# A change to a kernel

A Trainium2 kernel in raw Bass. Each change is traced through the code before it is run; then its result is given, and at the end why.

## The inputs

From the reference program:

~~~python
kernel_name = 'mk_decoder_preln_d1_seqx_r4_f0cea7'
~~~

The reference program's inputs, by name, type and shape:

~~~text
x: float32 [4, 1024, 256]
ctx_768: float32 [4, 77, 192]
L0_attn_W_in: float32 [1088, 256]
L0_attn_dw_weight: float32 [512, 4]
L0_attn_dw_bias: float32 [512]
L0_attn_W_bc: float32 [4096, 512]
L0_attn_W_out: float32 [256, 512]
L0_attn_skip: float32 [512]
L0_attn_A_log: float32 [32, 32]
L0_attn_dt_bias: float32 [32]
L0_xattn_wq: float32 [256, 256]
L0_xattn_bq: float32 [256]
L0_xattn_wk: float32 [192, 256]
L0_xattn_bk: float32 [256]
L0_xattn_wv: float32 [192, 256]
L0_xattn_bv: float32 [256]
L0_xattn_wo: float32 [256, 256]
L0_xattn_bo: float32 [256]
L0_ffn_sW1: float32 [1, 256, 1024]
L0_ffn_sb1: float32 [1, 1024]
L0_ffn_sW2: float32 [1, 1024, 256]
L0_ffn_sb2: float32 [1, 256]
L0_ffn_rW1: float32 [15, 256, 512]
L0_ffn_rb1: float32 [15, 512]
L0_ffn_rW2: float32 [15, 512, 256]
L0_ffn_rb2: float32 [15, 256]
L0_ffn_gW: float32 [256, 15]
L0_ffn_gb: float32 [15]
~~~

## The kernel

This version passes the check below. Parts that the changes do not touch are left out, as marked.

~~~python
from contextlib import ExitStack
import numpy as np
import concourse.bass as bass
from concourse import mybir
F32 = mybir.dt.float32
I32 = mybir.dt.int32
ALU = mybir.AluOpType
ACT = mybir.ActivationFunctionType
AX = mybir.AxisListType
P = 128
B, T, DM = 4, 1024, 256
NTOK = B * T
DI, H, N, DH = 512, 32, 32, 16
KCONV = 4
L = 64
CH = 4
UT = CH * L
NU = NTOK // UT
# ... lines 19 to 27 left out
        self.sem, self.per = sem, per
    def wait(self, eng, u, k):
        eng.wait_ge(self.sem, k if u is None else u * self.per + k)
def constants():
    c = {}
    c["ident"] = np.eye(P, dtype=np.float32)
# ... lines 34 to 37 left out
    r = np.ones((P, UT), np.float32)
# ... lines 39 to 41 left out
    c["parity"] = np.stack([par == 0, par == 1], 1).astype(np.float32)
    c["pick"] = np.tile(((np.arange(P) % 32)[:, None, None] == np.arange(4)[None, :, None]).astype(np.float32),
                        (1, 1, SK))
    c["onesz"] = np.tile((np.arange(32)[None] // DQ == np.arange(2)[:, None]).astype(np.float32)[None], (SK, 1, 1))
    c["onesrow"] = np.ones((1, P), np.float32)
    c["allones"] = np.ones((P, P), np.float32)
# ... lines 48 to 59 left out
PRING = [("xT", 0), ("xT", 1)] + [("val", m) for m in range(4)] + [("par",)]
PRING += [("gate", m) for m in range(4)] + [("vt", b) for b in range(B)]
PIDX = {k: i for i, k in enumerate(PRING)}
assert len(PRING) % PBANKS == 0
def projections(nc, d, x, st, wbc):
    with ExitStack() as ctx:
        def sb(name, shape, dt=F32):
            return ctx.enter_context(nc.sbuf_tensor("p_" + name, shape, dt))
        def ps(name, shape):
            return ctx.enter_context(nc.psum_tensor("pp_" + name, shape, F32))
        def sem(name):
            return ctx.enter_context(nc.semaphore("p_" + name))
        ident = sb("ident", [P, P])
# ... lines 73 to 91 left out
        NW = 4
        init_ready = sem("init_ready")
        x_in = sem("x_in")
# ... lines 95 to 110 left out
        for i in range(4):
            emptied |= {("xT", i): (xnt_ready, i + 1), ("val", i): (vraw_ready, i + 1),
# ... lines 113 to 119 left out
        def _(sp):
            sp.dma_start(xt[:], x.rearrange("(n p) m -> p n m", p=P)).then_inc(x_in, 16)
            for dst, src in ((ident[:], d["ident"]), (win[:], d["W_in"].rearrange("(k p) o -> p k o", p=P)),
# ... lines 123 to 149 left out
        def _(pe):
            pe.wait_ge(w_loaded, 16 * NW)
            def body(u, par, i):
# ... lines 153 to 162 left out
                for k in range(2):
                    o = put(("xT", k))
                    for a in range(PA):
                        mm = pe.transpose(o[:, a * P:(a + 1) * P], xn[:, par, a, k * P:(k + 1) * P], ident[:])
# ... lines 167 to 185 left out
                for b in range(B):
                    o = put(("vt", b))
                    for k in range(4):
                        mm = pe.transpose(o[:, k * P:(k + 1) * P],
                                          valt[:, par, k, :].rearrange("p (t b) -> p t b", b=B)[:, :, b], ident[:])
# ... lines 191 to 193 left out
        def _(act):
            act.wait_ge(stats_ready, 1)
            nc.scalar.activation(std[:], mv[:, :, 1], ACT.Sqrt, bias=epsln[:, 0:1]).then_inc(std_ready, 1)
            act.wait_ge(w_loaded, 16 * NW)
# ... lines 198 to 202 left out
            def body(u, par, i):
# ... lines 204 to 207 left out
                for k in range(2):
                    o = take(("xT", k))
# ... lines 210 to 232 left out
        def _(dve):
# ... lines 234 to 237 left out
            dve.wait_ge(x_in, 16)
# ... lines 239 to 248 left out
            dve.wait_ge(w_loaded, 16 * NW)
            dve.wait_ge(init_ready, 1)
            def body(u, par, i):
# ... lines 252 to 257 left out
                for a in range(PA):
                    n = bass.ds(u + a * NPASS, 1)
                    ins = V.tensor_scalar(xn[:, par, a, :], xt[:, n, :].rearrange("p a m -> p (a m)"),
                                          mv[:, n, 0:1].rearrange("p a m -> p (a m)"), rstd[:, n],
                                          ALU.subtract, ALU.mult)
                ins.then_inc(xn_ready.sem, 1)
                for k in range(4):
                    vraw_ready.wait(dve, u, k + 1)
                    link(V.tensor_copy(vraw[:, par, k, 0:PAD], vraw[:, 1 - par, k, PT:PT + PAD]))
                    link(V.tensor_scalar(cv[:, k, :], vraw[:, par, k, PAD:], convw[:, k, 3:4], convb[:, k:k + 1],
                                         ALU.mult, ALU.add))
                    for q in range(3):
                        ins = V.scalar_tensor_tensor(cv[:, k, :], vraw[:, par, k, q * B:q * B + PT],
                                                     convw[:, k, q:q + 1], cv[:, k, :], ALU.mult, ALU.add)
# ... lines 272 to 276 left out
def parameters(nc, d, st):
    with ExitStack() as ctx:
        def sb(name, shape):
            return ctx.enter_context(nc.sbuf_tensor("q_" + name, shape, F32))
        def sem(name):
            return ctx.enter_context(nc.semaphore("q_" + name))
# ... lines 283 to 286 left out
        ones = sb("ones", [P, L])
# ... lines 288 to 298 left out
        def _(sp):
# ... lines 300 to 302 left out
            for n, q in enumerate((1, 5, 2, 3, 4, 0)):
# ... lines 304 to 314 left out
        def _(dve):
# ... lines 316 to 325 left out
            V.memset(ones[:], 1.0)
# ... lines 327 to 332 left out
            link(V.tensor_scalar(yv[:], ey, 1.0 / 7, None, ALU.mult))
            for cst in (-1.0 / 6, 1.0 / 5, -1.0 / 4, 1.0 / 3, -1.0 / 2, 1.0):
                link(V.scalar_tensor_tensor(yv[:], yv[:], cst, ey, ALU.add, ALU.mult))
            V.tensor_scalar(dt, yv[:], DT_MIN, DT_MAX, ALU.max, ALU.min).then_inc(q_ready, 1)
            dve.wait_ge(q_ready, 1)
            link(V.tensor_scalar(th, th, 0.25, 0.25, ALU.mult, ALU.add))
            link(V.tensor_tensor(yv[:], dt, th, ALU.mult))
            link(V.tensor_scalar(qa[:], yv[:], 1.0, None, ALU.add))
            for c in range(UQ):
                for b in range(B):
                    ins = V.tensor_tensor_scan(by_chunk(qi[:])[:, c, :, b], by_chunk(qa[:])[:, c, :, b], ones[:], 1.0,
                                               ALU.mult, ALU.mult)
# ... lines 345 to 348 left out
            V.tensor_tensor(by_batch(q6[:, 5, :]), by_chunk(dt), by_chunk(qp[:]), ALU.mult).then_inc(q_ready, 1)
            V.reciprocal(q6[:, 2, :], qi[:]).then_inc(q_ready, 1)
            dve.wait_ge(q_ready, 3)
            V.tensor_tensor(by_batch(q6[:, 3, :]), by_chunk(dt), by_chunk(q6[:, 2, :]), ALU.mult).then_inc(q_ready, 1)
            dve.wait_ge(q_ready, 4)
            V.tensor_tensor(by_chunk(q6[:, 4, :]), by_batch(q6[:, 5, :]), by_batch(q6[:, 3, :]), ALU.mult) \
                .then_inc(q_ready, 1)
            V.tensor_tensor(q6[:, 0, :], dt, qp[:], ALU.mult).then_inc(q_ready, 1)
GP = G // 2
def mixer(nc, d, st, wbc, x, x1):
    with ExitStack() as ctx:
        def sb(name, shape, dt=F32):
            return ctx.enter_context(nc.sbuf_tensor(name, shape, dt))
        def ps(name, shape):
            return ctx.enter_context(nc.psum_tensor(name, shape, F32))
        def sem(name):
            return ctx.enter_context(nc.semaphore(name))
        ident = sb("ident", [P, P])
# ... lines 367 to 403 left out
        NW = 7
        set_ready = sem("set_ready")
# ... lines 406 to 412 left out
        x_in = sem("x_in")
# ... lines 414 to 445 left out
        x1v = x1.rearrange("(q r u s) m -> u r s q m", q=2, r=2, s=L)
        block = ctx.enter_context(nc.Block())
        @block.sync
        def _(sp):
            def heads(v, j):
                return v.rearrange("(g j) t -> j g t", j=J)[j].unsqueeze(0).broadcast_to([N, G, v.shape[-1]])
            def load_coefs(u):
                for j in range(J):
                    for i, q in enumerate((5, 3)):
# ... lines 455 to 470 left out
            def load_x(u):
                for r in range(2):
                    sp.dma_start(xs[L * r:L * r + L], xv[u, r]).then_inc(x_in, 16)
            def store_x(u):
                sp.wait_ge(x1_ready, u + 1)
                for r in range(2):
                    sp.dma_start(x1v[u, r], xs[L * r:L * r + L]).then_inc(x_out, 16)
# ... lines 478 to 496 left out
            for dst, src in (
                    (nega[:], d["A_states"]), (sel[:], d["sel"]), (ident[:], d["ident"]), (causal[:], d["causal"]),
# ... lines 499 to 504 left out
            sp.wait_ge(set_ready, 2)
# ... lines 506 to 513 left out
            for u in range(NU):
                n0 = GP * u
                more = u + 1 < NU
# ... lines 517 to 520 left out
                if more:
# ... lines 522 to 524 left out
                if more:
# ... lines 526 to 534 left out
                if more:
# ... lines 536 to 544 left out
                if more:
# ... lines 546 to 554 left out
        def _(pe):
            pe.wait_ge(w_loaded, 16 * NW)
            pe.wait_ge(set_ready, 2)
# ... lines 558 to 582 left out
            def inputs_turned(u, gp):
# ... lines 584 to 587 left out
                for v in range(2):
                    for b in range(B):
                        mm = pe.transpose(kp[:, v, b * P:(b + 1) * P],
                                          turns(bc[:, gp, v].rearrange("p i t -> p (i t)"))[:, :, b], ident[:])
# ... lines 592 to 655 left out
            for u in range(NU):
                for gp in range(GP):
                    un, gn = (u, GP - 1) if gp == 0 else (u + 1, gp - 1)
                    more = un < NU
                    inputs_turned(u, gp)
                    if more:
# ... lines 662 to 667 left out
                    if more:
# ... lines 669 to 673 left out
                    if more:
# ... lines 675 to 678 left out
        def _(act):
            act.wait_ge(w_loaded, 16 * NW)
            act.wait_ge(set_ready, 2)
            nc.scalar.activation(amat[:], nega[:], ACT.Exp).then_inc(set_ready, 1)
            act.wait_ge(set_ready, 3)
            nc.scalar.mul(nega[:], amat[:], -1.0).then_inc(set_ready, 1)
            act.wait_ge(set_ready, 4)
# ... lines 686 to 742 left out
            for u in range(NU):
                for gp in range(GP):
                    un, gn = (u, GP - 1) if gp == 0 else (u + 1, gp - 1)
                    more = un < NU
                    inputs_turned(u, gp)
                    if more:
# ... lines 749 to 756 left out
                    if more:
# ... lines 758 to 763 left out
        def _(dve):
# ... lines 765 to 788 left out
            V.memset(one[:], 1.0).then_inc(set_ready, 1)
            V.memset(epsb[:], EPS_BC).then_inc(set_ready, 1)
            dve.wait_ge(w_loaded, 16 * NW)
            dve.wait_ge(set_ready, 4)
            last = [None, None]
            def evolve(u, t0, t1):
# ... lines 795 to 798 left out
                for t in range(t0, t1):
                    made = [None, None]
                    for h in range(2):
# ... lines 802 to 804 left out
                        made[h] = mark(V.tensor_tensor(
                            uu[:, h], phi[:, t, ::-1, :, s],
                            coef[:, :, s, t].unsqueeze(2).broadcast_to([P, 2, 2, LANES // 2]), ALU.mult))
# ... lines 808 to 816 left out
            def accumulate(u):
                for h in range(2):
                    dve.wait_ge(ln_ready, G * u + B * h + B)
                    v = pinv[:, B * h:B * h + B, :].rearrange("p g (t b) -> p (g t) b", b=B)
                    for b in range(B):
                        ins = V.tensor_tensor_scan(v[:, :, b], resetm[:], v[:, :, b], 0.0, ALU.mult, ALU.add)
                ins.then_inc(cum_ready, 1)
            def factors(n):
# ... lines 825 to 828 left out
                V.tensor_tensor(nr[:], nr[:], pq[:, u % 2, :], ALU.mult).then_inc(fac_ready, 1)
            def ends(u):
# ... lines 831 to 833 left out
                link(V.tensor_tensor(pend[:, 0], pend[:, 1], iqe[:], ALU.mult))
                link(V.tensor_tensor(em[:], phi[:, L], pend[:].unsqueeze(2).broadcast_to([P, 2, 2, LANES]), ALU.mult))
            def inputs(u, gp):
# ... lines 837 to 839 left out
                scaled = [mark(V.tensor_tensor(bc[:, gp, 0:2, i, :], bc[:, gp, 0:2, i, :], fb[:, i], ALU.mult))
# ... lines 841 to 845 left out
                for i in range(2):
                    need(scaled[i])
                    V.tensor_tensor(split(fb[:, i]), rows(1, 0, 2 * gp + i), twice(bc[:, gp, 0, i, :]), ALU.mult)
                other = [mark(V.tensor_tensor(split(m[:]), rows(0, 1, 2 * gp + i), twice(bc[:, gp, 1, i, :]), ALU.mult))
                         for i, m in enumerate((m1, m2))]
                for i, m in enumerate((m1, m2)):
# ... lines 852 to 855 left out
            def read_out(u, gp):
# ... lines 857 to 860 left out
                decayed = [mark(V.tensor_tensor(fc[:, i], fc[:, i],
                                                pinv[:, 2 * gp + i, :].unsqueeze(1).broadcast_to([P, 2, UT]), ALU.mult))
                           for i in range(2)]
                scaled = []
                for i in range(2):
                    need(decayed[i])
                    scaled.append(mark(V.tensor_tensor(bc[:, gp, 2:4, i, :], bc[:, gp, 2:4, i, :], fc[:, i], ALU.mult)))
                for i in range(2):
                    need(scaled[i])
                    V.tensor_tensor(split(fc[:, i]), rows(0, 1, 2 * gp + i), twice(bc[:, gp, 2, i, :]), ALU.mult)
                dve.wait_ge(in_ready, n + 1)
                other = [mark(V.tensor_tensor(split(m[:]), rows(1, 1, 2 * gp + i), twice(bc[:, gp, 3, i, :]), ALU.mult))
                         for i, m in enumerate((m1, m2))]
                for i, m in enumerate((m1, m2)):
# ... lines 875 to 877 left out
            def mask(u, gp):
# ... lines 879 to 882 left out
                V.tensor_tensor(km[:].rearrange("p j (b t) -> p j b t", b=B),
                                kp[:, :, 0:UT].rearrange("p j (b t) -> p j b t", b=B),
                                causal[:].unsqueeze(1).unsqueeze(1).broadcast_to([P, J, B, L]), ALU.mult) \
                    .then_inc(km_ready, 1)
            def post(u, gp, read):
# ... lines 888 to 893 left out
                V.scalar_tensor_tensor(turns(m2[:, 1, :]), turns(valt[:, u % 2, gp, :]), skip[:, gp:gp + 1],
                                       yp[:, 0:UT].rearrange("p (b t) -> p t b", b=B), ALU.mult, ALU.add)
                hcf = hc[:, gp].rearrange("p v i b e -> p (v i b e)")
                link(V.tensor_tensor(ht, hcf, yp[:, UT:2 * UT], ALU.add))
                V.tensor_tensor(sg[:, gp, :], m2[:, 1, :], sg[:, gp, :], ALU.mult)
                for r in range(2):
                    ins = V.tensor_tensor(hu[:, r].rearrange("p k (x e) -> p k x e", e=DH),
                                          ht.rearrange("p (k x e) -> p k x e", k=2, e=DH),
                                          spread(em[:, r, :, 2 * B * gp:2 * B * (gp + 1)]), ALU.mult)
                link(ins)
                V.tensor_tensor(hcf.rearrange("p (r x) -> p r x", r=2), hu[:, :, 0, :], hu[:, :, 1, :], ALU.add) \
                    .then_inc(post_ready, 1)
                dve.wait_ge(post_ready, n + 1)
            def residual(u):
                dve.wait_ge(o_full, u + 1)
                dve.wait_ge(x_in, 32 * (u + 1))
                V.tensor_tensor(xs[:], yp[:].rearrange("p (q m) -> p q m", q=2), xs[:], ALU.add).then_inc(x1_ready, 1)
            evolve(0, 0, 16)
            accumulate(0)
            evolve(0, 16, L)
            factors(0)
            factors(1)
            inputs(0, 0)
            for u in range(NU):
                n0 = GP * u
                more = u + 1 < NU
                read_out(u, 0)
                if u > 0:
                    post(u - 1, 3, n0 + 1)
                factors(n0 + 2)
                ends(u)
                inputs(u, 1)
                read_out(u, 1)
                inputs(u, 2)
                mask(u, 0)
                if u > 0:
                    residual(u - 1)
                factors(n0 + 3)
                read_out(u, 2)
                post(u, 0, n0 + 3)
                inputs(u, 3)
                mask(u, 1)
                read_out(u, 3)
                if more:
                    evolve(u + 1, 0, 16)
                    factors(n0 + 4)
                post(u, 1, n0 + 4)
                if more:
                    evolve(u + 1, 16, 28)
                mask(u, 2)
                if more:
                    evolve(u + 1, 28, 44)
                    accumulate(u + 1)
                post(u, 2, n0 + 4)
                if more:
                    factors(n0 + 5)
                    evolve(u + 1, 44, 60)
                mask(u, 3)
                if more:
                    evolve(u + 1, 60, L)
                    inputs(u + 1, 0)
            post(NU - 1, 3, GP * NU)
            residual(NU - 1)
def attention(nc, d, x, x1):
    st = {k: nc.dram_tensor(k + "_scratch", shape, dt).ap() for k, shape, dt in (
        ("raw", (2, B, H, T), F32), ("sg", (NU, P, 4, UT), F32), ("vtok", (NU, 2, L, B, DI), F32),
        ("valt", (NU, P, 4, UT), F32), ("par", (NU, 6, H, UT), F32), ("fac", (NU * GP, P, UT), F32))}
    with nc.sbuf_tensor("wbc", [P, 4, G, 4, P], F32) as wbc:
        projections(nc, d, x, st, wbc)
        parameters(nc, d, st)
        mixer(nc, d, st, wbc, x, x1)
SK, DC = 77, 192
DQ = DM // 16
XU = 512
XNU = NTOK // XU
XA = XU // P
XF = 3
def cross_ring():
# ... lines 972 to 987 stand in the diff
def cross_attention(nc, d, x1, xres):
    with ExitStack() as ctx:
        def sb(name, shape):
            return ctx.enter_context(nc.sbuf_tensor("x_" + name, shape, F32))
        def ps(name, shape):
            return ctx.enter_context(nc.psum_tensor("xp_" + name, shape, F32))
        def sem(name):
# ... lines 995 to 1015 stand in the diff
        epsln = sb("epsln", [P, 1])
        bst = sb("bst", [P, NT, 6])
        mv = sb("mv", [P, NT, 2])
        std = sb("std", [P, NT])
        rstd = sb("rstd", [P, NT])
        xn = sb("xn", [P, XA, DM])
        xnt = sb("xnt", [P, 2, XU])
        qt = sb("qt", [P, 2, 2, XU])
        mx = sb("mx", [P, XA, 4, 32])
        mt = sb("mt", [P, XU])
        pt = sb("pt", [SK, 2, 4, XU])
        rec = sb("rec", [P, XU])
        ot = sb("ot", [P, 2, XU])
        ring = ps("ring", [P, 2, 512])
        sc = ps("scores", [P, 4, 512])
# ... lines 1031 to 1039 stand in the diff
        std_ready = sem("std_ready")
        chain_ready = sem("chain_ready")
        xn_ready = sem("xn_ready")
        xnt_ready = sem("xnt_ready")
        kraw_ready = sem("kraw_ready")
        kz_ready = sem("kz_ready")
        vz_ready = sem("vz_ready")
        qt_ready = sem("qt_ready")
        s_full = sem("s_full")
        mx_ready = sem("mx_ready")
        mt_ready = sem("mt_ready")
        st_full = sem("st_full")
        pt_ready = sem("pt_ready")
        o_done = sem("o_done")
        ot_ready = sem("ot_ready")
        x2_ready = sem("x2_ready")
        emptied = {}
        for i in range(2):
            emptied |= {("kT", i): (kraw_ready, i + 1), ("v", i): (vz_ready, 4 * i + 4)}
            for u in range(XNU):
                emptied |= {("xT", u, i): (xnt_ready, 2 * u + i + 1), ("q", u, i): (qt_ready, 2 * u + i + 1),
                            ("out", u, i): (x2_ready, 2 * u + i + 1), ("mT", u): (mt_ready, u + 1)}
        x1v = x1.rearrange("(n p) m -> p n m", p=P)
        block = ctx.enter_context(nc.Block())
        @block.sync
# ... lines 1065 to 1085 stand in the diff
                    taken, k = emptied[XRING[i - 2]]
                    pe.wait_ge(taken, k)
                return ring[:, i % 2, :]
            def normed_turned(u, k):
                pe.wait_ge(xn_ready, u + 1)
                o = put(("xT", u, k))
                for a in range(XA):
                    mm = pe.transpose(o[:, a * P:(a + 1) * P], xn[:, a, k * P:(k + 1) * P], ident[:])
                mm.then_inc(ring_full, 1)
            def queries(u, m):
                pe.wait_ge(xnt_ready, 2 * u + 2)
                o = put(("q", u, m))
                for k in range(2):
                    mm = pe.matmul(o, wq[:, k, m * P:(m + 1) * P], xnt[:, k, :], start=(k == 0), stop=(k == 1))
                mm.then_inc(ring_full, 1)
            def scores(u, a):
                if a == 0:
                    pe.wait_ge(qt_ready, 2 * u + 2)
                    if u > 0:
                        pe.wait_ge(pt_ready, 16 * u)
                else:
                    pe.wait_ge(mx_ready, 4 * u + a)
                for m in range(2):
                    for r in range(4):
                        rr = slice(32 * r, 32 * r + 32)
                        mm = pe.matmul(sc[:, r, 2 * SK * m:2 * SK * (m + 1)], qt[rr, u % 2, m, a * P:(a + 1) * P],
                                       kz[rr, u // 2, m].rearrange("p q k -> p (q k)"), start=True, stop=True)
                mm.then_inc(s_full, 1)
            def largest_turned(u):
                pe.wait_ge(mx_ready, 4 * u + 4)
                o = put(("mT", u))
                for a in range(XA):
                    mm = pe.transpose(o[:, a * P:(a + 1) * P], mx[:, a].rearrange("p r e -> p (r e)"), ident[:])
                mm.then_inc(ring_full, 1)
            def keyed(u, k):
                m, par = k // 2, k % 2
                for r in range(4):
                    rr = slice(32 * r, 32 * r + 32)
                    if k > 0:
                        pe.wait_ge(pt_ready, 16 * u + 4 * (k - 1) + r + 1)
                    pe.matmul(sc[0:SK, r, :], kz[rr, u // 2, m, par, :], qt[rr, u % 2, m, :], start=True, stop=False)
                if k == 0:
                    pe.wait_ge(mt_ready, u + 1)
                for r in range(4):
                    rr = slice(32 * r, 32 * r + 32)
                    mm = pe.matmul(sc[0:SK, r, :], pick[rr, k, :], mt[rr, :], start=False, stop=True)
                mm.then_inc(st_full, 1)
            def valued(u, k):
                m, par = k // 2, k % 2
                if par == 0 and 2 * u + m > 0:
                    pe.wait_ge(ot_ready, 2 * u + m)
                pe.wait_ge(pt_ready, 16 * u + 4 * k + 4)
                for r in range(4):
                    rr = slice(32 * r, 32 * r + 32)
                    pe.matmul(op[rr, :], vz[:, u // 2, 8 * m + 2 * r + par, :], pt[:, k % 2, r, :],
                              start=(par == 0), stop=(par == 1))
                for r in range(4):
                    rr = slice(32 * r, 32 * r + 32)
                    mm = pe.matmul(sump[rr, :], onesz[:, par, :], pt[:, k % 2, r, :],
                                   start=(par == 0), stop=(par == 1))
                mm.then_inc(o_done, 1)
            def outputs(u, i):
                pe.wait_ge(ot_ready, 2 * u + 2)
                o = put(("out", u, i))
                for a in range(2):
                    c = (2 * i + a) * P
                    for m in range(2):
                        mm = pe.matmul(o[:, a * DM:(a + 1) * DM], ot[:, m, c:c + P], wo[:, m, :],
                                       start=(m == 0), stop=(m == 1))
# ... lines 1155 to 1161 stand in the diff
            for i in range(2):
                o = put(("v", i))
# ... lines 1164 to 1171 stand in the diff
            queries(0, 0)
            queries(0, 1)
# ... lines 1174 to 1206 stand in the diff
                return ring[:, i % 2, :]
            def roots(n0, n1, count):
                act.wait_ge(stat_ready, count)
                nc.scalar.activation(std[:, n0:n1], mv[:, n0:n1, 1], ACT.Sqrt, bias=epsln[:, 0:1]) \
                    .then_inc(std_ready, 1)
            def normed_turned(u, k):
                o = take(("xT", u, k))
                nc.scalar.copy(xnt[:, k, :], o).then_inc(xnt_ready, 1)
            def queries(u, m):
                o = take(("q", u, m))
                nc.scalar.activation(qt[:, u % 2, m, :], o, ACT.Identity, bias=bq[:, m:m + 1]).then_inc(qt_ready, 1)
            for m in range(2):
                o = take(("kT", m))
                nc.scalar.activation(kraw[:, m].rearrange("p b s -> p (b s)"), o[:, 0:B * SK], ACT.Identity,
                                     bias=bk[:, m:m + 1]).then_inc(kraw_ready, 1)
            for i in range(2):
                o = take(("v", i))
                for a in range(2):
                    v = o[0:SK, a * DM:(a + 1) * DM].rearrange("p (h q e) -> p h q e", q=2, e=DQ)
                    for q in range(2):
                        nc.scalar.copy(vz[:, 2 * i + a, q::2, q * DQ:(q + 1) * DQ], v[:, :, q, :]) \
                            .then_inc(vz_ready, 1)
            roots(0, XF * XA, 1)
            for k in range(2):
                normed_turned(0, k)
            for m in range(2):
                queries(0, m)
            for u in range(XNU):
                if u == 1:
                    roots(XF * XA, NT, 2)
                if u + 1 < XNU:
                    for k in range(2):
                        normed_turned(u + 1, k)
                    for m in range(2):
                        queries(u + 1, m)
                o = take(("mT", u))
                nc.scalar.mul(mt[:], o, -1.0).then_inc(mt_ready, 1)
                for k in range(4):
                    act.wait_ge(st_full, 4 * u + k + 1)
                    if 4 * u + k >= 2:
                        act.wait_ge(o_done, 4 * u + k - 1)
                    for r in range(4):
                        nc.scalar.activation(pt[:, k % 2, r, :], sc[0:SK, r, :], ACT.Exp, scale=DQ ** -0.5) \
                            .then_inc(pt_ready, 1)
        @block.vector
        def _(dve):
            V = nc.vector
            chain = [0]
            def link(ins):
                chain[0] += 1
                ins.then_inc(chain_ready, 1)
                dve.wait_ge(chain_ready, chain[0])
            V.memset(epsln[:], EPS_LN).then_inc(set_ready, 1)
# ... lines 1260 to 1271 stand in the diff
                    ins = V.bn_aggr(mv[:, n, :], bst[:, n, :])
                ins.then_inc(stat_ready, 1)
            def roots(n0, n1, count):
                dve.wait_ge(std_ready, count)
                link(V.reciprocal(rstd[:, n0:n1], std[:, n0:n1]))
            def normed(u):
                if u > 0:
                    dve.wait_ge(ring_full, XIDX[("xT", u - 1, 1)] + 1)
                for a in range(XA):
                    n = XA * u + a
                    ins = V.tensor_scalar(xn[:, a, :], xres[:, n, :], mv[:, n, 0:1], rstd[:, n:n + 1],
                                          ALU.subtract, ALU.mult)
                ins.then_inc(xn_ready, 1)
                dve.wait_ge(xn_ready, u + 1)
                xr = xres[:, XA * u:XA * u + XA, :]
                link(V.tensor_tensor(xr, xr, bob[:].unsqueeze(1).broadcast_to([P, XA, DM]), ALU.add))
            def largest(u, a):
                dve.wait_ge(s_full, 4 * u + a + 1)
                if a == 0 and u > 0:
                    dve.wait_ge(ring_full, XIDX[("mT", u - 1)] + 1)
                V.tensor_reduce(mx[:, a, :, 0:4], sc[:, :, 0:4 * SK].rearrange("p r (q k) -> p r q k", q=4),
                                AX.X, ALU.max).then_inc(mx_ready, 1)
            def divided(u, m):
                dve.wait_ge(o_done, 4 * u + 2 * m + 2)
                link(V.reciprocal(rec[:], sump[:]))
                V.tensor_tensor(ot[:, m, :], op[:], rec[:], ALU.mult).then_inc(ot_ready, 1)
            def residual(u, i):
                dve.wait_ge(ring_full, XIDX[("out", u, i)] + 1)
                n = XA * u + 2 * i
                V.tensor_tensor(xres[:, n:n + 2, :], ring[:, XIDX[("out", u, i)] % 2, :]
                                .rearrange("p (a m) -> p a m", a=2), xres[:, n:n + 2, :], ALU.add) \
                    .then_inc(x2_ready, 1)
            stats(0, XF * XA)
            dve.wait_ge(w_loaded, 16 * NW)
            roots(0, XF * XA, 1)
            normed(0)
            for m in range(2):
                dve.wait_ge(kraw_ready, m + 1)
                for par in range(2):
                    V.tensor_scalar(kz[:, :, m, par, :], kraw[:, m], parity[:, par:par + 1], None, ALU.mult) \
# ... lines 1312 to 1330 stand in the diff
            dve.wait_ge(x2_ready, 2 * XNU)
NE, TOPK, FF = 15, 3, 512
RT = 256
NRT = (TOPK * NTOK + NE * (RT - 1)) // RT
NROW = (NRT + 2) * RT
XP = 24
XW = DM + 2
NFILL = 16
ZR = NROW // P // NFILL
NACC = NTOK + RT
NB = NTOK // 512
def experts(nc, d, xres, out):
    with ExitStack() as ctx:
        def sb(name, shape, dt=F32):
            return ctx.enter_context(nc.sbuf_tensor("f_" + name, shape, dt))
        def ps(name, shape):
            return ctx.enter_context(nc.psum_tensor("fp_" + name, shape, F32))
        def sem(name):
            return ctx.enter_context(nc.semaphore("f_" + name))
        xg = nc.dram_tensor("xg_scratch", (NROW, XW), F32).ap()
        acc = nc.dram_tensor("acc_scratch", (NACC, DM), F32).ap()
        ident = sb("ident", [P, P])
        ones = sb("ones", [1, P])
        before = sb("before", [P, P])
        allones = sb("allones", [P, P])
        thr = sb("thr", [P, NTOK // RT])
        tids = sb("tids", [1, NRT + 2])
        padid = sb("padid", [P, ZR], I32)
        tokid = sb("tokid", [P, NT], I32)
        gw = sb("gw", [P, 2, NE])
        gb = sb("gb", [1, NE])
        bs1 = sb("bs1", [P, 2, 4])
        ws1 = sb("ws1", [P, 2, 2, FF])
        ws2 = sb("ws2", [P, 2, 4, DM])
        b1 = sb("b1", [P, 2, 4])
        b2 = sb("b2", [NE + 1, DM])
        w1 = sb("w1", [P, 2, 2, FF])
        w2 = sb("w2", [P, 2, 4, DM])
        epsln = sb("epsln", [P, 1])
        fill = sb("fill", [P, ZR, XW])
        bst = sb("bst", [P, NT, 6])
        mv = sb("mv", [P, NT, 2])
        std = sb("std", [P, NT])
        rstd = sb("rstd", [P, NT])
        xn = sb("xn", [P, NT, XW])
        xnt = sb("xnt", [P, 2, NTOK])
        lg = sb("lg", [P, NT, NE])
        mx = sb("mx", [P, NT])
        sm = sb("sm", [P, NT])
        pr = sb("pr", [P, NT, XP])
        top = sb("top", [P, NT, 8])
        rest = sb("rest", [P, NT, XP])
        mask = sb("mask", [P, NT, NE])
        gate = sb("gate", [P, NT, NE + 1])
        gt = sb("gt", [NE + 1, 2, 512])
        ct = sb("ct", [P, 2, NT, NE])
        off = sb("off", [P, NT + 1, NE])
        cmp_ = sb("cmp", [P, NE, NTOK // RT])
        incl = sb("incl", [P, NE + 1])
        ntl = sb("ntl", [P, NE])
        first = sb("first", [P, NE])
        sv = sb("sv", [P, NT, NE])
        s8 = sb("s8", [P, NT, 8])
        rowid = sb("rowid", [P, NT, TOPK], I32)
        eq = sb("eq", [P, NT, NE])
        gk = sb("gk", [P, TOPK, NT])
        tcmp = sb("tcmp", [1, NRT + 2, NE])
        tef = sb("tef", [1, NRT + 2])
        te = sb("te", [1, NRT + 2], I32)
        hT = sb("hT", [P, 2, 4, 512])
        xr = sb("xr", [P, 2, 2, XW])
        meta = sb("meta", [P, 2, 2, 2])
        xrt = sb("xrt", [P, 2, 2, RT])
# ... lines 1404 to 1407 left out
        NW = 11
# ... lines 1409 to 1453 left out
        def _(sp):
            for dst, src in ((ident[:], d["ident"]), (ones[:], d["onesrow"]), (before[:], d["before"]),
# ... lines 1456 to 1481 left out
            for n, nb in enumerate([*range(2, NB), 0, 1]):
                sp.wait_ge(y_used, n + 3)
                sp.dma_start(accv[:, 4 * nb:4 * nb + 4, :], xres[:, 4 * nb:4 * nb + 4, :]).then_inc(acc_in, 16)
# ... lines 1485 to 1526 left out
        def _(pe):
            pe.wait_ge(w_loaded, 16 * NW)
            for i in range(NT):
# ... lines 1530 to 1532 left out
                for k in range(2):
                    mm = pe.transpose(hp[:, i % 2, k * P:(k + 1) * P], xn[:, i, k * P:(k + 1) * P], ident[:])
                mm.then_inc(xt_full, 1)
            for i in range(NT):
# ... lines 1537 to 1540 left out
                mm = pe.matmul(o, ones[:], gb[:], start=False, stop=True)
# ... lines 1542 to 1565 left out
            def gates_turned(n, nb, bank):
                for a in range(4):
                    mm = pe.transpose(hp[0:NE + 1, bank, a * P:(a + 1) * P], gate[:, 4 * nb + a, :], ident[:])
# ... lines 1569 to 1613 left out
            def turn(par):
                for k in range(2):
                    for a in range(2):
                        mm = pe.transpose(yp[:, 2 + par, k * RT + a * P:k * RT + (a + 1) * P],
                                          xr[:, par, a, k * P:(k + 1) * P], ident[:])
# ... lines 1619 to 1642 left out
        def _(act):
            act.wait_ge(mv_ready, 1)
            nc.scalar.activation(std[:], mv[:, :, 1], ACT.Sqrt, bias=epsln[:, 0:1]).then_inc(std_ready, 1)
            act.wait_ge(w_loaded, 16 * NW)
# ... lines 1647 to 1699 left out
        def _(dve):
# ... lines 1701 to 1712 left out
            for i in range(NT):
                ins = V.bn_stats(bst[:, i, :], xres[:, i, :])
# ... lines 1715 to 1720 left out
            for i in range(NT):
                V.tensor_scalar(xn[:, i, 0:DM], xres[:, i, :], mv[:, i, 0:1], rstd[:, i:i + 1],
                                ALU.subtract, ALU.mult).then_inc(xn_ready, 1)
            dve.wait_ge(w_loaded, 16 * NW)
# ... lines 1725 to 1727 left out
            for i in range(0, NT, 4):
                ins = V.tensor_tensor(xres[:, i:i + 4, :], xres[:, i:i + 4, :], xn[:, i:i + 4, 0:DM], ALU.add)
# ... lines 1730 to 1735 left out
            def accumulate(nb):
                xr4 = xres[:, 4 * nb:4 * nb + 4, :].rearrange("p (b a) m -> p b (a m)", b=2)
# ... lines 1738 to 1743 left out
            link(V.tensor_tensor(pr[:, :, 0:NE], lg[:], per(sm[:], NE), ALU.mult))
# ... lines 1745 to 1752 left out
            V.tensor_tensor(gate[:, :, 0:NE], pr[:, :, 0:NE], mask[:], ALU.mult).then_inc(gate_ready, 1)
# ... lines 1754 to 1768 left out
            link(V.tensor_scalar(first[:], incl[:, 0:NE], float(RT), 1.0, ALU.mult, ALU.add))
            link(V.tensor_tensor(sv[:], cum, off[:, 0:NT, :], ALU.add))
            link(V.tensor_tensor(sv[:], sv[:], each(first[:], NT), ALU.add))
            link(V.tensor_tensor(sv[:], sv[:], mask[:], ALU.mult))
# ... lines 1773 to 1775 left out
            for k in range(TOPK):
                link(V.tensor_tensor(eq[:], sv[:], per(s8[:, :, k], NE), ALU.is_equal))
                link(V.tensor_tensor(eq[:], eq[:], gate[:, :, 0:NE], ALU.mult))
# ... lines 1779 to 1791 left out
            def weighted(t, par, i):
# ... lines 1793 to 1796 left out
                for a in range(2):
                    V.tensor_scalar(yr[:, par, a, :], yp[:, par, a * DM:(a + 1) * DM], meta[:, par, a, 1:2], None,
                                    ALU.mult).then_inc(yr_ready, 1)
# ... lines 1800 to 1805 left out
def program(nc, d, out):
    x1 = nc.dram_tensor("x1_scratch", (NTOK, DM), F32).ap()
    attention(nc, d, d["x"].rearrange("b t m -> (b t) m"), x1)
    with nc.sbuf_tensor("xres", [P, NT, DM], F32) as xres:
        cross_attention(nc, d, x1, xres)
        experts(nc, d, xres, out)
def layouts(inputs):
# ... lines 1813 to 1826 left out
    r["ctxT"] = np.asarray(inputs["ctx_768"]).transpose(0, 2, 1)
    for k in ("wq", "wk", "wv", "wo"):
        r[k] = inputs["L0_xattn_" + k]
    r["bv"] = np.asarray(inputs["L0_xattn_bv"])[None]
    r["bo"] = np.tile(np.asarray(inputs["L0_xattn_bo"])[None], (P, 1))
    for k in ("bq", "bk"):
# ... lines 1833 to 1856 left out
~~~

## The check

Each version is built for the chip and then run in the instruction-level simulator with its race detector on. The run must end, and the outputs must be finite and agree with the reference within bounds. A version can fail by a data race, a semaphore race, a deadlock, NaN or inf, wrong values, a read of memory that it has not written, or a refusal by the build. The simulator fills memory that was never written with NaN and refuses most reads of bytes that still belong to an earlier tile.

## Change 1, to the kernel above

~~~diff
--- before.py
+++ after.py
@@ -972,16 +972,10 @@
     tiles = [("kT", 0), ("kT", 1), ("v", 0), ("v", 1), ("xT", 0, 0), ("xT", 0, 1), ("q", 0, 0), ("q", 0, 1)]
     for u in range(XNU):
         if u + 1 < XNU:
-            tiles += [("xT", u + 1, 0), ("xT", u + 1, 1)]
+            tiles += [("xT", u + 1, 0), ("xT", u + 1, 1), ("q", u + 1, 0), ("q", u + 1, 1)]
+        tiles.append(("mT", u))
         if u > 0:
-            tiles.append(("out", u - 1, 0))
-        if u + 1 < XNU:
-            tiles.append(("q", u + 1, 0))
-        if u > 0:
-            tiles.append(("out", u - 1, 1))
-        if u + 1 < XNU:
-            tiles.append(("q", u + 1, 1))
-        tiles.append(("mT", u))
+            tiles += [("out", u - 1, 0), ("out", u - 1, 1)]
     return tiles + [("out", XNU - 1, 0), ("out", XNU - 1, 1)]
 XRING = cross_ring()
 XIDX = {k: i for i, k in enumerate(XRING)}
@@ -995,21 +989,19 @@
             return ctx.enter_context(nc.semaphore("x_" + name))
         ident = sb("ident", [P, P])
         parity = sb("parity", [P, 2])
-        ones = sb("ones", [1, P])
         wq = sb("wq", [P, 2, DM])
         wo = sb("wo", [P, 2, DM])
         wka = sb("wka", [P, DM])
         wkb = sb("wkb", [DC - P, DM])
         wva = sb("wva", [P, DM])
-        wvb = sb("wvb", [DC - P, DM])
+        wvb = sb("wvb", [DC - P + 1, DM])
         bq = sb("bq", [P, 2])
         bk = sb("bk", [P, 2])
-        bv = sb("bv", [1, DM])
         bob = sb("bob", [P, DM])
         pick = sb("pick", [P, 4, SK])
         onesz = sb("onesz", [SK, 2, 32])
         ca = sb("ca", [P, B, SK])
-        cb = sb("cb", [DC - P, B, SK])
+        cb = sb("cb", [DC - P + 1, B, SK])
         kraw = sb("kraw", [P, 2, B, SK])
         kz = sb("kz", [P, B, 2, 2, SK])
         vz = sb("vz", [SK, B, 16, 2 * DQ])
@@ -1031,9 +1023,10 @@
         op = ps("o", [P, 512])
         sump = ps("sum", [P, 512])
         w_loaded = sem("w_loaded")
-        NW = 17
+        NW = 16
         set_ready = sem("set_ready")
         x_first = sem("x_first")
+        x_next = sem("x_next")
         x_in = sem("x_in")
         ring_full = sem("ring_full")
         stat_ready = sem("stat_ready")
@@ -1065,21 +1058,22 @@
         def _(sp):
             sp.dma_start(xres[:, 0:XA, :], x1v[:, 0:XA, :]).then_inc(x_first, 16)
             for dst, src in (
-                    (ident[:], d["ident"]), (parity[:], d["parity"]), (ones[:], d["onesrow"]),
+                    (ident[:], d["ident"]), (parity[:], d["parity"]),
                     (ca[:], d["ctxT"][:, 0:P].rearrange("b p s -> p b s")),
-                    (cb[:], d["ctxT"][:, P:DC].rearrange("b p s -> p b s")),
-                    (wka[:], d["wk"][0:P]), (wkb[:], d["wk"][P:DC]), (wva[:], d["wv"][0:P]), (wvb[:], d["wv"][P:DC]),
-                    (bq[:], d["bq"]), (bk[:], d["bk"]), (bv[:], d["bv"]),
+                    (cb[0:DC - P], d["ctxT"][:, P:DC].rearrange("b p s -> p b s")),
+                    (wka[:], d["wk"][0:P]), (wkb[:], d["wk"][P:DC]), (wva[:], d["wv"][0:P]),
+                    (wvb[0:DC - P], d["wv"][P:DC]), (wvb[DC - P:], d["bv"]), (bq[:], d["bq"]), (bk[:], d["bk"]),
                     (wq[:], d["wq"].rearrange("(k p) o -> p k o", p=P)),
                     (wo[:], d["wo"].rearrange("(k p) o -> p k o", p=P)),
                     (bob[:], d["bo"]), (pick[:], d["pick"]), (onesz[:], d["onesz"])):
                 sp.dma_start(dst, src).then_inc(w_loaded, 16)
-            for u in range(1, XNU):
-                sp.dma_start(xres[:, XA * u:XA * u + XA, :], x1v[:, XA * u:XA * u + XA, :]).then_inc(x_in, 16)
-            sp.wait_ge(x_in, 16 * (XNU - 1))
+            sp.dma_start(xres[:, XA:XF * XA, :], x1v[:, XA:XF * XA, :]).then_inc(x_next, 16)
+            sp.dma_start(xres[:, XF * XA:, :], x1v[:, XF * XA:, :]).then_inc(x_in, 16)
+            sp.wait_ge(x_in, 16)
         @block.tensor
         def _(pe):
             pe.wait_ge(w_loaded, 16 * NW)
+            pe.wait_ge(set_ready, 5)
             def put(key):
                 i = XIDX[key]
                 if i >= 2:
@@ -1155,7 +1149,7 @@
                 mm.then_inc(ring_full, 1)
             for m in range(2):
                 o = put(("kT", m))
-                for k, (w, c) in enumerate(((wka, ca), (wkb, cb))):
+                for k, (w, c) in enumerate(((wka, ca), (wkb, cb[0:DC - P]))):
                     mm = pe.matmul(o[:, 0:B * SK], w[:, m * P:(m + 1) * P], c[:].rearrange("p b s -> p (b s)"),
                                    start=(k == 0), stop=(k == 1))
                 mm.then_inc(ring_full, 1)
@@ -1164,8 +1158,7 @@
                 for a in range(2):
                     b = 2 * i + a
                     pe.matmul(o[0:SK, a * DM:(a + 1) * DM], ca[:, b], wva[:], start=True, stop=False)
-                    pe.matmul(o[0:SK, a * DM:(a + 1) * DM], cb[:, b], wvb[:], start=False, stop=False)
-                    mm = pe.matmul(o[0:SK, a * DM:(a + 1) * DM], ones[:, 0:SK], bv[:], start=False, stop=True)
+                    mm = pe.matmul(o[0:SK, a * DM:(a + 1) * DM], cb[:, b], wvb[:], start=False, stop=True)
                 mm.then_inc(ring_full, 1)
             normed_turned(0, 0)
             normed_turned(0, 1)
@@ -1174,33 +1167,33 @@
             pe.wait_ge(kz_ready, 4)
             for u in range(XNU):
                 more, behind = u + 1 < XNU, u > 0
-                scores(u, 0)
-                if more:
-                    normed_turned(u + 1, 0)
-                    normed_turned(u + 1, 1)
-                scores(u, 1)
+                for a in range(2):
+                    scores(u, a)
+                    if more:
+                        normed_turned(u + 1, a)
+                for a in range(2):
+                    scores(u, 2 + a)
+                    if more:
+                        queries(u + 1, a)
+                largest_turned(u)
+                keyed(u, 0)
+                keyed(u, 1)
+                valued(u, 0)
                 if behind:
                     outputs(u - 1, 0)
-                if more:
-                    queries(u + 1, 0)
-                scores(u, 2)
+                keyed(u, 2)
+                valued(u, 1)
                 if behind:
                     outputs(u - 1, 1)
-                scores(u, 3)
-                if more:
-                    queries(u + 1, 1)
-                largest_turned(u)
-                keyed(u, 0)
-                for k in range(1, 4):
-                    keyed(u, k)
-                    valued(u, k - 1)
+                keyed(u, 3)
+                valued(u, 2)
                 valued(u, 3)
             for i in range(2):
                 outputs(XNU - 1, i)
         @block.scalar
         def _(act):
             act.wait_ge(w_loaded, 16 * NW)
-            act.wait_ge(set_ready, 4)
+            act.wait_ge(set_ready, 5)
             def take(key):
                 i = XIDX[key]
                 act.wait_ge(ring_full, i + 1)
@@ -1260,12 +1253,15 @@
             V.memset(vz[:], 0.0).then_inc(set_ready, 1)
             V.memset(mx[:], 0.0).then_inc(set_ready, 1)
             V.memset(rec[:], 0.0).then_inc(set_ready, 1)
+            V.memset(cb[DC - P:], 1.0).then_inc(set_ready, 1)
             def stats(n0, n1):
                 for n in range(n0, n1):
                     if n == 0:
                         dve.wait_ge(x_first, 16)
                     if n == XA:
-                        dve.wait_ge(x_in, 16 * (XNU - 1))
+                        dve.wait_ge(x_next, 16)
+                    if n == XF * XA:
+                        dve.wait_ge(x_in, 16)
                     ins = V.bn_stats(bst[:, n, :], xres[:, n, :])
                 link(ins)
                 for n in range(n0, n1):
@@ -1312,19 +1308,21 @@
                         .then_inc(kz_ready, 1)
             normed(1)
             for u in range(XNU):
+                for a in range(XA):
+                    largest(u, a)
                 if u > 0:
                     divided(u - 1, 1)
-                for a in range(XA):
-                    largest(u, a)
-                    if u > 0 and 1 <= a <= 2:
-                        residual(u - 1, a - 1)
                 if u == 0:
                     stats(XF * XA, NT)
                 if u == 1:
                     roots(XF * XA, NT, 2)
                 if u + 2 < XNU:
                     normed(u + 2)
+                if u > 0:
+                    residual(u - 1, 0)
                 divided(u, 0)
+                if u > 0:
+                    residual(u - 1, 1)
             divided(XNU - 1, 1)
             for i in range(2):
                 residual(XNU - 1, i)
~~~

### Trace

1. The diff, in order.
   - `cross_ring`: per u the ring becomes xT0, xT1, q0, q1 (of u+1), mT(u), out0, out1 (of u-1).
   - Buffers: `ones` and `bv` go; `wvb` and `cb` grow from 64 to 65 partitions.
   - Semaphores: `NW` goes from 17 to 16; `x_next` is new.
   - Sync: the bias row loads into `wvb[64:]`; the remaining `xres` loads become two DMAs, on `x_next` and `x_in`.
   - Tensor: a wait on `set_ready` 5; the kT loop uses `cb[0:64]`; the v loop folds the bias into K=65; the main loop is reordered, with outputs(u-1, ·) moved in among `keyed`/`valued`.
   - Scalar: `set_ready` 4 becomes 5.
   - Vector: a memset of `cb[64:]`; new stats waits; the loop order of `largest`, `divided` and `residual` changes.

2. Loads. The list is ident, parity, ca, cb, wka, wkb, wva, wvb, the bias row, bq, bk, wq, wo, bob, pick, onesz. That is 16 DMAs, so 256 equals `16 * NW`. The removed `ones` and `bv` have no printed reader left in this function.

3. The bias row. Is row 64 written before it is read? `wvb[DC - P:]` is loaded under `w_loaded`. `V.memset(cb[DC - P:], 1.0)` is the fifth `set_ready` increment, after epsln, vz, mx and rec. The tensor queue waits for 256 and for 5. The memset starts at partition 64, a quadrant start, and is disjoint from the DMA into rows 0 to 63. Both operands of the v matmul have 65 partitions, and its product adds 1.0 times the bias. The kT pair still contracts over 64 rows on both sides. The flags stay start, then stop.

4. `xres` loads. NT=32, XA=4, XF=3, XNU=8. `x_first` covers n 0..3, `x_next` 4..11, `x_in` 12..31. `stats(0, 12)` waits at n=0 and n=4; `stats(12, 32)` waits at n=12. Each semaphore has one DMA and is waited on at its full 16, so partial counts cannot mislead.

5. Ring order against issue order. At a middle u the tensor queue issues xT(u+1,0), xT(u+1,1), q(u+1,0), q(u+1,1), mT(u), out(u-1,0), out(u-1,1), which is the list exactly. At u=0 there are no outs. At u=7 only mT(7), out(6,0), out(6,1) are left, then out(7,0), out(7,1). The `ring_full` counts therefore match `XIDX`.

6. Could the ring waits deadlock?
   - xT(u+1,0) and xT(u+1,1) wait for `x2_ready` of out(u-2,0) and out(u-2,1). The vector queue reaches those residuals in its iteration u-1, the second after `divided(u-1, 0)`, which needs `o_done` 4(u-1)+2 from valued(u-1,1).
   - out(u-1,0) waits for q(u+1,1) to be emptied, and out(u-1,1) for mT(u). The scalar queue does both before its exponentials of u.
   - `mT(7)` waits for out(5,0), emptied in vector iteration 6.
   No cycle appears here.

7. Could the vector order block? `valued(u, 0)` needs `ot_ready` 2u, from `divided(u-1, 1)`. That now follows the four `largest(u, ·)`, which need only `scores(u, ·)`, issued earlier. `valued(u, 2)` needs `ot_ready` 2u+1 from `divided(u, 0)`. Before it stands `residual(u-1, 0)`, which needs out(u-1,0), issued after valued(u,0). The chain runs forward.

8. `op` and `sump` across the move. `divided(u-1, 1)` reads them later than before, but valued(u,0) still waits for `ot_ready` 2u. `valued(u, 2)` waits for 2u+1. These banks stay guarded.

9. `ot` across the move. It is `sb("ot", [P, 2, XU])`, with no parity on u. `outputs(u-1, i)` reads `ot[:, m, c:c + P]` for both m: i=0 takes columns 0..255, i=1 takes 256..511. `divided(u, 0)` overwrites `ot[:, 0, :]`, all 512 columns. What holds that write until outputs(u-1,1) has read?

10. The waits of `divided(u, 0)`, at u=1: `dve.wait_ge(o_done, 6)`, which valued(1,1) supplies, and its own chain. Earlier on the vector queue is `residual(0, 0)`, waiting on `ring_full` for out(0,0). The tensor queue order is valued(1,0), outputs(0,0), keyed(1,2), valued(1,1), outputs(0,1), keyed(1,3), valued(1,2). So outputs(0,0) is covered twice over. `outputs(0, 1)` comes after valued(1,1), the instruction whose increment releases the vector write.

11. Does another line close it? `residual(0, 1)`, which waits for `ring_full` of out(0,1), now stands after `divided(u, 0)`. In the old loop both residuals ran between `largest` calls, ahead of `divided(u, 0)`, so that wait was the guard. From the tensor side, `outputs` waits for `ot_ready` 2(u-1)+2 = 2 and for mT(1) to be emptied, both satisfied before. `ot_ready` 3 is awaited only by valued(1,2), after the read. The Trainium skill's overview page says engines are independent processors and synchronize only through semaphores; nothing here connects the two.

12. The race in full: from u=1 to u=7, after `o_done` 4u+2 the tensor engine reads `ot[:, 0, 256:512]` for tile u-1 while the vector engine runs `reciprocal` and then writes `ot[:, 0, :]` for tile u. The reciprocal takes time, so the values may often survive, but no semaphore orders the pair. `divided(u, 1)` is safe: it waits for `o_done` 4u+4, past outputs(u-1,1).

13. Remaining places. `xn`: `normed(u+2)` waits for `ring_full` of xT(u+1,1). `mx`: `largest(u, 0)` waits for mT(u-1). `pt`: the exponential k waits for `o_done` 4u+k-1. `sc`: keyed(u,0) follows the wait on `mx_ready` 4u+4. All hold.

14. Forecast. The bias fold, the loads and the ring appear sound. The moved `residual(u-1, 1)` took away the only wait that kept `divided(u, 0)` behind outputs(u-1,1). The expected first failure is an unordered read and write of `ot` in SBUF at u=1; any wrong values would follow from it.

Verdict before the run: it fails with a data race (chance of passing: 4 in 100).

### Result

The version failed with a data race.

~~~text
RaceCondition: Single-core race (core 0)
WRITE(x_ot) without proper synchronization with prior op READ(x_ot) which is PE instruction #15157, but this WRITE is only synchronized with PE instructions through #15156.
Prior Instruction I-33070 :  PE Matmult wait:S[x_mt_ready]>=2 out=[dt.float32@xp_ring_set+512:[[1024, 128], [1, 256]]] in=[dt.float32@x_wo_set:[[512, 128], [1, 256]], dt.float32@x_ot_set+256:[[1024, 128], [1, 128]]] start_tensor_calc=True stop_tensor_calc=False tile_size=(128, 128) tile_position=(0, 0) 
Current Instruction I-34487 : DVE TensorTensor wait:S[x_chain_ready]>=11 out=[dt.float32@x_ot_set:[[1024, 128], [1, 512]]] in=[dt.float32@xp_o_set:[[512, 128], [1, 512]], dt.float32@x_rec_set:[[512, 128], [1, 512]]] op=AluOpType.mult  update:S[x_ot_ready]++1
~~~

## Trying a fix

Steps 11 and 12 found this. `I-33070`, with `x_mt_ready` >= 2 and `x_ot_set+256`, opens `outputs(0, 1)`; `I-34487` is the multiply of `divided(1, 0)`. PE is ordered only through #15156. The read needs a wait before the write, as `residual(0, 1)` gave.

~~~diff
--- before.py
+++ after.py
@@ -1321,7 +1321,6 @@
                 if u > 0:
                     residual(u - 1, 0)
+                    residual(u - 1, 1)
                 divided(u, 0)
-                if u > 0:
-                    residual(u - 1, 1)
             divided(XNU - 1, 1)
             for i in range(2):
~~~

At u=1, `residual(0, 1)` waits for `ring_full` 20, the last matmul of `outputs(0, 1)`, before `divided(1, 0)` writes `ot`. The new risk is a deadlock, but that matmul needs only `ot_ready` 2, `mt_ready` 2 and `valued(1, 1)`; `ot_ready` 3 is first needed by `valued(1, 2)`, issued later. No count or space changes. The ring, `pt`, `sc` and `mx` waits also recount cleanly, so a hidden second fault looks unlikely. Chance of passing: 93 in 100.

The patched version passed the check.

The pass confirms that the wait of `residual(u - 1, 1)` holds `divided(u, 0)` behind the read; the patched version was not run on a chip. It cures the fault. It gives up that residual's later place, and the overlap of `divided(u, 0)` with `outputs(u - 1, 1)`. A bare `ring_full` wait before the multiply in `divided` would order it too, untried.

## Why change 1 failed

The rule comes from the code: `ot = sb("ot", [P, 2, XU])` has one slot for every u, so each write must be ordered after the last read of the bytes it overwrites. Before the change at least two things gave that order. Both residuals ran between the `largest` calls, ahead of `divided(u, 0)`, with their `ring_full` waits. The tensor queue also issued `outputs(u - 1, 1)` before `scores(u, 3)`, so `valued(u, 1)` came after it, and the wait of `divided(u, 0)` for `o_done` 4u+2 covered the read too. The change moved `outputs(u - 1, 1)` behind `valued(u, 1)` and `residual(u - 1, 1)` behind `divided(u, 0)`, which took away both.

A chip is exposed too: the Trainium skill's overview page says engines synchronize only through semaphores. Whether timing there would corrupt values is not run.

The trace in hindsight. Steps 9 to 11 decided it, and the message names the pair they found. Step 11 is incomplete where it says of the old loop "that wait was the guard", and step 14 blames only the moved `residual(u-1, 1)`. In the old order the `o_done` wait of `divided(u, 0)` was a guard as well, and the move of `outputs(u - 1, 1)` on the tensor queue removed it. Only in the new tensor order would the residual's wait have been the only guard.

A slip, on the last trip: step 6 says "out(u-1,0) waits for q(u+1,1) to be emptied", but at u=7 no q(8,1) exists, and out(6,0) waits for out(5,1). Vector iteration 6 empties that. The first line of step 6 likewise fails on the first two trips, where no out(u-2, ·) exists: xT(1,0) and xT(1,1) wait for q(0,0) and q(0,1), xT(2,0) for q(1,1) and xT(2,1) for mT(0), all emptied by the scalar queue before its exponentials of u=0. The conclusion of no cycle stands, and the patched version ran to its end. Step 7 says that the four `largest(u, ·)` need only `scores(u, ·)`, but for u > 0 `largest(u, 0)` also waits for `ring_full` of mT(u-1), as step 13 has it. That tile is issued earlier, so nothing blocks. The other counts recompute: 16 loads, 5 sets, `ot_ready` 2 and 3.

Step 12's "the values may often survive" is a guess about timing. The patched version's pass supports the bias fold, the split loads and the new ring order, since it keeps them all; no run tested one of them alone.

To carry over. When a consumer's wait is moved past a write on the same queue, or a reader is moved past the instruction whose increment a writer waits for, check whether the old order also protected a buffer that the write reuses. Place the last reader against the instruction whose increment now releases the writer.
